# A change to a kernel

A Trainium2 kernel in raw Bass for eight cores. Each change is traced through the code before it is run; then its result is given, and at the end why.

## The inputs

From the reference program:

~~~python
kernel_name = 'mk_seq_preln_d2_jaxref_1024_3ebe4b'
~~~

The reference program's inputs, by name, type and shape, before any split over the cores:

~~~text
L0_attn_x: float32 [8, 2048, 1024]
L0_attn_norm_scale: float32 [1024]
L0_attn_w_in: float32 [1024, 4256]
L0_attn_conv_weight: float32 [4, 2048]
L0_attn_conv_bias: float32 [2048]
L0_attn_A_log: float32 [32]
L0_attn_dt_bias: float32 [32]
L0_attn_w_out: float32 [2048, 1024]
L0_ffn_W1: float32 [4096, 1024]
L0_ffn_b1: float32 [4096]
L0_ffn_W2: float32 [1024, 4096]
L0_ffn_b2: float32 [1024]
L1_attn_Wq: float32 [1024, 1024]
L1_attn_Wk: float32 [1024, 1024]
L1_attn_Wv: float32 [1024, 1024]
L1_attn_Wg: float32 [1024, 1024]
L1_attn_bg: float32 [1024]
L1_attn_Wo: float32 [1024, 1024]
L1_ffn_w_gate: int32 [3072, 1024]
L1_ffn_w_up: int32 [3072, 1024]
L1_ffn_w_down: int32 [1024, 3072]
~~~

## The kernel

This version passes the check below. Parts that the changes do not touch are left out, as marked.

~~~python
from contextlib import ExitStack
import numpy as np
import concourse.bass as bass
import concourse.mybir as mybir
from concourse.bass_utils import run_bass_kernel_spmd
from concourse.alu_op_type import AluOpType as ALU
F32 = mybir.dt.float32
BF16 = mybir.dt.bfloat16
I32 = mybir.dt.int32
AF = mybir.ActivationFunctionType
AX = mybir.AxisListType
D = 1024
T = 2048
DI = 2048
NH = 32
KC = 8
TILE = 512
PHASES = "ABCD"
class Scope:
    def __init__(self, nc, main, prefix):
        self.nc, self.main, self.prefix = nc, main, prefix
        self.stack = ExitStack()
    def sb(self, name, shape, dtype):
        return self.stack.enter_context(self.nc.sbuf_tensor(self.prefix + name, shape, dtype))
    def ps(self, name, shape, dtype):
        return self.stack.enter_context(self.nc.psum_tensor(self.prefix + name, shape, dtype))
    def sems(self, names):
        return {n: self.main.enter_context(self.nc.semaphore(self.prefix + n)) for n in names.split()}
    def close(self):
        self.stack.close()
def phase_A(nc, main, G):
    ntiles = T // TILE
    NQ = 4
    NG = 6
    NS = 8
    NU = 50
    P = Scope(nc, main, "pA_")
    xr, sid, sidb = G["xr"], G["sid"], G["sidb"]
    def ext(name, shape):
        return nc.dram_tensor(name, shape, F32, kind="ExternalInput").ap()
    W = ext("A_W", [NU, 128, 1024])
# ... lines 42 to 50 left out
    wt = nc.dram_tensor("A_wt_scr", [NU, 128, 1024 + 32], BF16).ap()[:, :, 0:1024]
    xn = G["xn0"]
    U = Scope(nc, main, "pAx_")
# ... lines 54 to 60 left out
    sbm = [P.sb(f"sbm{i}", [128, TILE + 4], BF16) for i in range(4)]
    halo = P.sb("halo", [128, 64], BF16)
# ... lines 63 to 77 left out
    BT = P.sb("BT", [128, 256], BF16)
# ... lines 79 to 92 left out
    CE = [P.sb(f"CE{i}", [128, TILE], BF16) for i in range(4)]
    eb = [P.sb(f"eb{i}", [128, TILE], F32) for i in range(2)]
    cvt = eb
    U = Scope(nc, main, "pAu_")
# ... lines 97 to 99 left out
    U = Scope(nc, main, "pAv_")
    xq = [U.sb(f"xq{i}", [128, TILE], BF16) for i in range(4)]
    t1 = [U.sb(f"t1_{i}", [128, TILE], F32) for i in range(2)]
    rms, var = t1
    U.close()
    eps = G["eps"]
    onesD = G["onesD"]
    U = Scope(nc, main, "pAp_")
    bank = [U.ps(f"bank{i}", [128, 512], F32) for i in range(8)]
    U.close()
    U = Scope(nc, main, "pAq_")
    bankb = [U.ps(f"bankb{i}", [128, 1024], BF16) for i in range(8)]
    U.close()
    stat = bank[6:8]
    expb = (bank[0], bank[5])
    gate_first = (3, 4, 5, 0, 2, 3)
    S = P.sems("d_ini d_late d_x0 d_x0b d_x1 d_x2 d_x3 d_c0 d_c1 d_c2 d_c3 d_c4 d_c5 d_c6 d_w0 d_w1 d_w2 d_w3 d_w4 d_w5 d_w6 d_w7 "
               "d_L v_sel v_ini a_eA v_eA a_xq p_st a_ln v_ln v_xn g_res "
               "p_pj a_pj a_cx v_cv a_cv a_dt v_dt p_ms v_ms a_bt p_gt a_gt p_hT v_X v_X2 p_sU v_st a_sb g_dec "
               "d_s0 d_s1 a_ws p_E a_E v_M p_y a_y g_CE v_yg p_w p_o v_o")
    G["ring"] = [S["d_w%d" % k] for k in range(NS)], 16 * NU * ntiles // NS
    def load_piece(e, k):
        if k >= 2:
            e.wait_ge(S["a_ws"], k - 1)
        e.dma_start(ws[k % 2][:], G["B_piece"](k)).then_inc(S["d_s%d" % (k % 2)], 16)
    FIRST, CONV, SCAN = (0, 6, 26, 45), (0, 4, 3, 3), (0, 10, 10, 10)
    AFTER_SCAN = {38: 0, 40: 1, 44: 2, 46: 3, 48: 4, 49: 5}
    def x_tile(i, c):
        return xr[:, c * T + i * TILE:c * T + (i + 1) * TILE]
    CASTS = (0, 2, 6, 10, 18, 24, 34)
    def nth_E(m):
        return 4 + m + max(0, min((m - 1) // 2, 12))
    def nth_eL(p):
        return p if p < 4 else 7 + 3 * (p - 4)
    def out_bank(i, dm):
        return bank[(10 + dm) % 6] if dm < 6 or i == ntiles - 1 else bank[dm]
    def unit_used(n):
        i, u = divmod(n, NU)
        if u < 18:
            return S["p_pj"], 18 * i + u + 1
        if u < 34:
            return S["p_gt"], 16 * i + u - 17
        return S["p_o" if u % 2 else "p_w"], 8 * i + (u - 34) // 2 + 1
    def bcast(ap, shape, axis):
        return ap.unsqueeze(axis).broadcast_to(shape)
    def sp(e):
        xv = xr[:].rearrange("p (c t) -> p c t", c=KC)
        xi = G["x_in"].rearrange("(c p) t -> p c t", p=128)
        e.dma_start(xv[:, 0:4, 0:TILE], xi[:, 0:4, 0:TILE]).then_inc(S["d_x0"], 16)
        e.dma_start(xv[:, 4:8, 0:TILE], xi[:, 4:8, 0:TILE]).then_inc(S["d_x0b"], 16)
        for i in range(ntiles):
            for u in range(NU):
# ... lines 152 to 154 left out
                if u == 18:
# ... lines 156 to 160 left out
                    for l in range(2):
                        for q in range(NQ):
                            e.dma_start(Rh[64 + 2 * q + l:65 + 2 * q + l, :].rearrange("l (h t) -> l h t", h=NH),
                                        Lst[32 * l:32 * l + 32, q * 128:(q + 1) * 128]).then_inc(S["d_L"], 16)
                if u == 24 and i + 1 < ntiles:
                    e.dma_start(xv[:, :, (i + 1) * TILE:(i + 2) * TILE],
# ... lines 167 to 179 left out
    def norm_sums(e, i, j):
        n = 16 * i + j
        if n >= 4:
            e.wait_ge(S["p_st"], n - 3)
        e.activation(xq[n % 4][:], x_tile(i % ntiles, j // 2), AF.Square if j % 2 else AF.Copy).then_inc(S["a_xq"], 1)
    def norm_scales(e, i):
        b = 6 * i
        e.wait_ge(S["p_st"], 16 * i + 15)
        if i > 0:
            e.wait_ge(S["g_res"], 24 * i)
            e.wait_ge(S["v_xn"], 16 * i)
        e.activation(mean[:], stat[0][:, 0:TILE], AF.Copy).then_inc(S["a_ln"], 1)
        e.wait_ge(S["a_ln"], b + 1)
        e.activation(rms[:], mean[:], AF.Square).then_inc(S["a_ln"], 1)
        e.wait_ge(S["v_ln"], 4 * i + 1)
        e.activation(rstd[:], var[:], AF.Ln, bias=eps[:, 0:1]).then_inc(S["a_ln"], 1)
        e.wait_ge(S["a_ln"], b + 3)
        e.activation(rstd[:], rstd[:], AF.Exp, scale=-0.5).then_inc(S["a_ln"], 1)
        e.wait_ge(S["v_ln"], 4 * i + 3)
        e.activation(var[:], var[:], AF.Ln, bias=epsr[:, 0:1]).then_inc(S["a_ln"], 1)
        e.wait_ge(S["a_ln"], b + 5)
        e.activation(var[:], var[:], AF.Exp, scale=-0.5).then_inc(S["a_ln"], 1)
    def plain_scales(e, a):
        n = ntiles + a
        b = 6 * ntiles + 3 * a
        e.wait_ge(S["p_st"], 16 * n + 15)
        e.wait_ge(S["v_xn"], 16 * n)
        e.wait_ge(S["g_res"], 24 * ntiles)
        e.activation(rms[:], stat[0][:, 0:TILE], AF.Square).then_inc(S["a_ln"], 1)
        e.wait_ge(S["v_ln"], 4 * ntiles + a + 1)
        e.activation(rstd[:], var[:], AF.Ln, bias=eps[:, 0:1]).then_inc(S["a_ln"], 1)
        e.wait_ge(S["a_ln"], b + 2)
        e.activation(rstd[:], rstd[:], AF.Exp, scale=-0.5).then_inc(S["a_ln"], 1)
    def sum_piece(e, k):
        e.wait_ge(S["d_s%d" % (k % 2)], 16 * (k // 2 + 1))
        e.activation(ws[k % 2][:], ws[k % 2][:], AF.Abs,
                     accum_out=G["acc"][:, k:k + 1]).then_inc(S["a_ws"], 1)
    def conv_silu(e, i, c):
        n = 16 * i + c
        e.wait_ge(S["v_cv"], 5 * n + 4)
        if i > 0 and c == 0:
            e.wait_ge(S["p_o"], 8 * i)
        e.activation(hb[:, c * TILE:(c + 1) * TILE], cvt[n % 2][:], AF.Silu).then_inc(S["a_cv"], 1)
    def gate_silu(e, i, j):
        n = 16 * i + j
        r = gate_first[j] if j < NG else (j - NG) % 6
        e.wait_ge(S["p_gt"], n + 1)
        if n >= NG:
            e.wait_ge(S["v_yg"], n - NG + 1)
        e.activation(sg[n % NG][:], bank[r][:, 0:TILE], AF.Silu).then_inc(S["a_gt"], 1)
    def exp_L(e, i, p):
        n = 16 * i + p
        e.wait_ge(S["p_E"], 48 * i + nth_eL(p) + 1)
        if n >= 2:
            e.wait_ge(S["g_CE"], n - 1)
        e.activation(eb[n % 2][:], expb[nth_eL(p) % 2][:, 0:TILE], AF.Exp, scale=-1.0).then_inc(S["a_E"], 1)
    def y_out(e, i, b):
        q, k = divmod(b, 4)
        e.wait_ge(S["p_y"], 32 * i + 2 * b + 2)
        dst = hb[:].rearrange("p (j t) -> p j t", j=16)[:, 4 * k:4 * k + 4, q * 128:(q + 1) * 128]
        e.activation(dst, bank[2 + b % 2][:, 0:TILE].rearrange("p (j t) -> p j t", j=4),
                     AF.Copy).then_inc(S["a_y"], 1)
    def state_cast(e, i, q):
        n = 4 * i + q
        e.wait_ge(S["v_st"], 2 * n + 2)
        if n >= 1:
            e.wait_ge(S["p_y"], 8 * n)
        dst = stateb[(n + 1) % 2][:].rearrange("p (j f c) -> p j f c", j=16, f=2)
        src = state[:].rearrange("p (j c) -> p j c", j=16)
        for half in range(2):
            r = slice(64 * half, 64 * half + 64)
            e.activation(dst[r, :, half, :], src[r], AF.Copy).then_inc(S["a_sb"], 1)
    def act(e):
        e.dma_start(scw[:], convT).then_inc(S["d_ini"], 16)
# ... lines 254 to 258 left out
        e.dma_start(shalf[:], halfs).then_inc(S["d_ini"], 16)
        e.wait_ge(S["v_ini"], 1)
        e.wait_ge(S["d_x0"], 16)
        for j in range(16):
# ... lines 263 to 266 left out
        e.wait_ge(S["d_ini"], 112)
        e.activation(negA[:], salog[:], AF.Exp).then_inc(S["a_eA"], 1)
        for i in range(ntiles):
            e.wait_ge(S["p_pj"], 18 * i + 1)
# ... lines 271 to 275 left out
            e.wait_ge(S["a_pj"], 18 * i + 1)
            e.activation(R1[:], R0[:], AF.Abs, bias=sdtb[:, 0:1]).then_inc(S["a_dt"], 1)
            e.wait_ge(S["a_dt"], 7 * i + 2)
            e.activation(R1[:], R1[:], AF.Exp, scale=-1.0).then_inc(S["a_dt"], 1)
            e.wait_ge(S["a_dt"], 7 * i + 3)
            e.activation(R1[:], R1[:], AF.Ln, bias=1.0).then_inc(S["a_dt"], 1)
            e.wait_ge(S["p_pj"], 18 * i + 2)
            if i > 0:
                e.wait_ge(S["g_CE"], 16 * i)
            e.activation(C2[:], bank[1][:, 0:TILE], AF.Copy).then_inc(S["a_pj"], 1)
            for c in range(16):
                n = 16 * i + c
                src = bank[(2 + c) % 6]
                e.wait_ge(S["p_pj"], 18 * i + 3 + c)
                if n >= 4:
                    e.wait_ge(S["v_cv"], 5 * (n - 3))
                e.activation(sbm[n % 4][:, 3:3 + TILE], src[:, 0:TILE], AF.Copy).then_inc(S["a_cx"], 1)
                if n >= 2:
                    e.wait_ge(S["a_cv"], n - 1)
                e.activation(cvt[n % 2][:], src[:, 0:TILE], AF.Identity, scale=scw[:, 4 * c + 3:4 * c + 4],
                             bias=scb[:, c:c + 1]).then_inc(S["a_pj"], 1)
                if c == 1:
                    e.wait_ge(S["v_dt"], 10 * i + 7)
                    if i > 0:
                        e.wait_ge(S["p_E"], 48 * i)
                        e.wait_ge(S["d_L"], 128 * i)
                    e.activation(Lst[0:32, :], R2[:], AF.Copy, scale=-1.0).then_inc(S["a_dt"], 1)
                    e.activation(R1[:], R2[:], AF.Exp).then_inc(S["a_dt"], 1)
                if c == 2:
                    e.wait_ge(S["v_dt"], 10 * i + 9)
                    e.activation(R3[:], R3[:], AF.Exp).then_inc(S["a_dt"], 1)
# ... lines 307 to 350 left out
    def norm_dve(e, i):
        b = 4 * i
        e.wait_ge(S["p_st"], 16 * i + 16)
        e.wait_ge(S["a_ln"], 6 * i + 2)
        e.tensor_tensor(var[:], stat[1][:, 0:TILE], rms[:], ALU.subtract).then_inc(S["v_ln"], 1)
        e.wait_ge(S["a_ln"], 6 * i + 4)
        e.tensor_tensor(rms[:], rstd[:], rstd[:], ALU.mult).then_inc(S["v_ln"], 1)
        e.wait_ge(S["v_ln"], b + 2)
        e.tensor_tensor(var[:], rms[:], var[:], ALU.mult).then_inc(S["v_ln"], 1)
        e.wait_ge(S["a_ln"], 6 * i + 6)
        e.tensor_tensor(stat[1][:, 0:TILE], rstd[:], var[:], ALU.mult).then_inc(S["v_ln"], 1)
        if i > 0:
            e.wait_ge(S["p_gt"], 16 * i)
    def norm_chunk(e, i, c):
        n = 16 * i + 2 * c
        e.tensor_tensor(t1[c % 2][:], x_tile(i, c), stat[0][:, 0:TILE], ALU.subtract).then_inc(S["v_xn"], 1)
        if c == 0:
            e.wait_ge(S["v_ln"], 4 * i + 4)
        e.wait_ge(S["v_xn"], n + 1)
        e.scalar_tensor_tensor(xn[:, c * TILE:(c + 1) * TILE], t1[c % 2][:], snsc[:, c:c + 1], stat[1][:, 0:TILE],
                               ALU.mult, ALU.mult).then_inc(S["v_xn"], 1)
    def plain_dve(e, a, dst):
        n = ntiles + a
        b = 6 * ntiles + 3 * a
        e.wait_ge(S["p_st"], 16 * n + 16)
        e.wait_ge(S["a_ln"], b + 1)
        e.tensor_tensor(var[:], stat[1][:, 0:TILE], rms[:], ALU.subtract).then_inc(S["v_ln"], 1)
        e.wait_ge(S["p_gt"], 16 * ntiles)
        e.wait_ge(S["a_ln"], b + 3)
        for c in range(KC):
            e.tensor_tensor(t1[c % 2][:], x_tile(a, c), stat[0][:, 0:TILE], ALU.subtract).then_inc(S["v_xn"], 1)
            e.wait_ge(S["v_xn"], 16 * n + 2 * c + 1)
            e.tensor_tensor(dst[:, c * TILE:(c + 1) * TILE], t1[c % 2][:], rstd[:], ALU.mult).then_inc(S["v_xn"], 1)
    def add_out(e, i, dm):
        if dm == 0:
            e.wait_ge(S["g_res"], 24 * (i + 1))
        e.wait_ge(S["p_o"], 8 * i + dm + 1)
        e.tensor_tensor(x_tile(i, dm), x_tile(i, dm), out_bank(i, dm)[:, 0:TILE], ALU.add).then_inc(S["v_o"], 1)
# ... lines 389 to 401 left out
                                 zero32[:, 0:1], ALU.mult, ALU.add).then_inc(S["v_dt"], 1)
    def dt_second(e, i):
        e.wait_ge(S["a_dt"], 7 * i + 5)
        e.wait_ge(S["v_dt"], 10 * i + 7)
        e.scalar_tensor_tensor(Lst[32:64, :], R2[:], -1.0, Lst[0:32, :], ALU.mult,
                               ALU.subtract).then_inc(S["v_dt"], 1)
        L4 = R2[:].rearrange("p (q t) -> p q t", q=NQ)
        e.tensor_tensor(R3[:].rearrange("p (q t) -> p q t", q=NQ), L4[:, :, 127:128].broadcast_to([NH, NQ, 128]),
                        L4, ALU.subtract).then_inc(S["v_dt"], 1)
        e.wait_ge(S["a_dt"], 7 * i + 6)
        e4 = R1[:].rearrange("p (q t) -> p q t", q=NQ)
        e.tensor_tensor(eLd[:].rearrange("p (q j) -> p q j", q=NQ), bcast(spick[:], [NH, NQ, 16], 1),
                        e4[:, :, 127:128].broadcast_to([NH, NQ, 16]), ALU.mult).then_inc(S["v_dt"], 1)
    def conv(e, i, c):
        n = 16 * i + c
        b = 5 * n
        src = sbm[n % 4]
        hal = halo[:, 4 * c:4 * c + 3]
        e.tensor_copy(src[:, 0:3], hal).then_inc(S["v_cv"], 1)
        e.wait_ge(S["a_cx"], n + 1)
        e.wait_ge(S["a_pj"], 18 * i + 3 + c)
        for k in range(3):
            e.wait_ge(S["v_cv"], b + 1 + k)
            e.scalar_tensor_tensor(cvt[n % 2][:], src[:, k:k + TILE], scw[:, 4 * c + k:4 * c + k + 1], cvt[n % 2][:],
                                   ALU.mult, ALU.add).then_inc(S["v_cv"], 1)
        e.tensor_copy(hal, src[:, TILE:TILE + 3]).then_inc(S["v_cv"], 1)
    def hT(q, hh):
        return bankb[3 if q == 0 and hh == 1 else 4][:].rearrange("p (j f c) -> p j f c", j=8, f=2)
    def x_out_of_psum(e, i, q, hh):
        n = 4 * i + q
        if hh == 0 and n >= 2:
            e.wait_ge(S["p_y"], 8 * (n - 1))
        e.wait_ge(S["p_hT"], 2 * n + hh + 1)
        xv = Xd[n % 2][:].rearrange("p (j k c) -> p j k c", j=16, k=3)
        dt = msb[:, q * 32 + 16 * hh:q * 32 + 16 * hh + 16].rearrange("p (j f) -> p j f", f=2)
        e.tensor_tensor(xv[:, 8 * hh:8 * hh + 8, 0:3:2, :], hT(q, hh),
                        bcast(dt, [128, 8, 2, 64], 3), ALU.mult).then_inc(S["v_X"], 1)
    def x_decayed(e, i, q, hh):
        n = 4 * i + q
        if hh == 0 and n >= 1:
            e.wait_ge(S["p_sU"], n)
        ed = msb[:, 128 + q * 32 + 16 * hh:128 + q * 32 + 16 * hh + 16].rearrange("p (j f) -> p j f", f=2)
        e.tensor_tensor(X2[:, 1024 * hh:1024 * hh + 1024].rearrange("p (j f c) -> p j f c", j=8, f=2), hT(q, hh),
                        bcast(ed, [128, 8, 2, 64], 3), ALU.mult).then_inc(S["v_X2"], 1)
    def dve(e):
# ... lines 447 to 453 left out
        e.memset(stateb[0][:], 0.0)
        e.memset(stateb[1][:], 0.0).then_inc(S["v_ini"], 1)
        for l in range(2):
            r = slice(32 * l, 32 * l + 32)
            e.tensor_copy(Rh[r, :].rearrange("k (h t) -> k h t", h=NH),
                          bcast(sid[r, r], [32, NH, 128], 2)).then_inc(S["v_sel"], 1)
        e.wait_ge(S["d_ini"], 112)
        e.wait_ge(S["v_ini"], 1)
        norm_dve(e, 0)
        for c in range(KC):
            norm_chunk(e, 0, c)
        e.wait_ge(S["a_eA"], 1)
        e.tensor_scalar(negA[:], negA[:], -1.0, None, ALU.mult, ALU.bypass).then_inc(S["v_eA"], 1)
        e.wait_ge(S["v_eA"], 1)
        for i in range(ntiles):
            dt_first(e, i)
# ... lines 470 to 507 left out
                hj = hb[:, j * TILE:(j + 1) * TILE]
                e.tensor_tensor(hj, hj, sg[(16 * i + j) % NG][:], ALU.mult).then_inc(S["v_yg"], 1)
            if i + 1 < ntiles:
                norm_dve(e, i + 1)
                for c in range(KC):
                    norm_chunk(e, i + 1, c)
                    if c >= 5:
                        add_out(e, i, c - 5)
            else:
                plain_dve(e, 0, xn)
                for dm in range(4):
                    add_out(e, i, dm)
                plain_dve(e, 1, xn1)
            for dm in range(3 if i + 1 < ntiles else 4, KC):
                add_out(e, i, dm)
    def pool(e):
        e.dma_start(wt[0:2], W[0:2]).then_inc(S["d_c0"], 16)
        e.wait_ge(S["d_x0b"], 16)
        e.dma_start(wt[2:6], W[2:6]).then_inc(S["d_c1"], 16)
        e.dma_start(wt[6:10], W[6:10]).then_inc(S["d_c2"], 16)
        e.dma_start(Lst[64:72, :], lrow).then_inc(S["d_late"], 16)
        e.dma_start(slate[:], late).then_inc(S["d_late"], 16)
        e.dma_start(wt[10:18], W[10:18]).then_inc(S["d_c3"], 16)
        for i in range(ntiles):
            for c in range(KC):
                b = 24 * i + 3 * c
                tmp = ptmp[c % 2]
                if c == 0:
                    e.wait_ge(S["a_ln"], 6 * i + 4)
                e.tensor_tensor(tmp[:], x_tile(i, c), mean[:], ALU.subtract).then_inc(S["g_res"], 1)
                e.wait_ge(S["g_res"], b + 1)
                e.tensor_tensor(tmp[:], tmp[:], rstd[:], ALU.mult).then_inc(S["g_res"], 1)
                e.wait_ge(S["g_res"], b + 2)
                e.wait_ge(S["v_xn"], 16 * i + 2 * c + 1)
                e.tensor_tensor(x_tile(i, c), x_tile(i, c), tmp[:], ALU.add).then_inc(S["g_res"], 1)
            if i == 0:
                e.dma_start(wt[18:24], W[18:24]).then_inc(S["d_c4"], 16)
            e.wait_ge(S["a_pj"], 18 * i + 2)
            for pc in range(16):
                m = 16 * i + pc
                q = pc // 4
                n = 4 * i + q
                if pc % 4 == 2:
                    e.wait_ge(S["v_ms"], 2 * i + 1)
                    if n >= 1:
                        e.wait_ge(S["v_st"], 2 * n)
                        e.wait_ge(S["a_sb"], 2 * n)
                    sv = state[:].rearrange("p (j c) -> p j c", j=16)
                    e.tensor_tensor(sv, sv, bcast(msb[:, 256 + 16 * q:272 + 16 * q], [128, 16, 64], 2),
                                    ALU.mult).then_inc(S["g_dec"], 1)
                e.wait_ge(S["a_E"], 48 * i + nth_eL(pc) + 1)
                if m >= 4:
                    e.wait_ge(S["p_y"], 2 * m - 6)
                e.tensor_tensor(CE[m % 4][:].rearrange("p (j t) -> p j t", j=4),
                                eb[m % 2][:].rearrange("p (j t) -> p j t", j=4),
                                bcast(C2[:, q * 128:(q + 1) * 128], [128, 4, 128], 1),
                                ALU.mult).then_inc(S["g_CE"], 1)
                if i == 0 and pc == 0:
                    e.dma_start(wt[24:34], W[24:34]).then_inc(S["d_c5"], 16)
                if i == 0 and pc == 4:
                    e.dma_start(wt[34:50], W[34:50]).then_inc(S["d_c6"], 16)
    def norm_pe(e, i, j):
        e.wait_ge(S["a_xq"], 16 * i + j + 1)
        e.matmul(stat[j % 2][:, 0:TILE], onesD[:], xq[(16 * i + j) % 4][:], start=(j < 2),
                 stop=(j >= 14)).then_inc(S["p_st"], 1)
    def project(e, i, u, dst):
        n = NU * i + u
        e.wait_ge(S["d_w%d" % (n % NS)], 16 * (n // NS + 1))
        for k in range(KC):
            op = e.matmul(dst[:, 0:TILE], ring[n % NS][:, k * 128:(k + 1) * 128], xn[:, k * TILE:(k + 1) * TILE],
                          start=(k == 0), stop=(k == KC - 1))
        return op
    def exp_free(e, i, s):
        if s >= 2:
            e.wait_ge(S["a_E"], 48 * i + s - 1)
    def exponents(e, i, m):
        q, g = divmod(m, 8)
        s = nth_E(m)
        exp_free(e, i, s)
        e.matmul(expb[s % 2][:, 0:TILE], Lst[:, q * 128:(q + 1) * 128], Rh[:, g * 512:(g + 1) * 512],
                 start=True, stop=False)
        e.matmul(expb[s % 2][:, 0:TILE], sidb[:], slate[:], start=False, stop=True).then_inc(S["p_E"], 1)
    def rows_L(e, i, p):
        q, b = divmod(p, 4)
        s = nth_eL(p)
        exp_free(e, i, s)
        for k in range(4):
            j = 4 * b + k
            op = e.matmul(expb[s % 2][:, k * 128:(k + 1) * 128], Rh[0:64, j * 256 + 64:j * 256 + 192],
                          Lst[0:64, q * 128:(q + 1) * 128], start=True, stop=True)
        op.then_inc(S["p_E"], 1)
    def transposes(e, i, q, hh):
        n = 2 * (4 * i + q) + hh
        if q > 0:
            e.wait_ge(S["v_X"], n)
            e.wait_ge(S["v_X2"], n)
        for c in range(8):
            op = e.transpose(bankb[3 if q == 0 and hh == 1 else 4][:, c * 128:(c + 1) * 128],
                             hb[:, (8 * hh + c) * TILE + q * 128:(8 * hh + c) * TILE + (q + 1) * 128], sidb[:])
        op.then_inc(S["p_hT"], 1)
    def pe(e):
        id32 = sid[0:32, 0:32]
        e.wait_ge(S["v_ini"], 1)
        for j in range(16):
            norm_pe(e, 0, j)
        for i in range(ntiles):
            e.wait_ge(S["v_xn"], 16 * (i + 1))
            for u in range(18):
                if u >= 6:
# ... lines 617 to 649 left out
            if i == 0:
                e.wait_ge(S["v_sel"], 2)
                e.wait_ge(S["d_late"], 32)
            for p in range(4):
                rows_L(e, i, p)
            e.wait_ge(S["d_L"], 128 * (i + 1))
            for m in range(32):
                q, g = divmod(m, 8)
# ... lines 658 to 680 left out
                for k in range(2):
# ... lines 682 to 684 left out
                    M = Mb[m % 4]
# ... lines 686 to 717 left out
            for dm in range(KC):
                if i + 1 == ntiles and dm == 4:
                    e.wait_ge(S["v_xn"], 16 * (ntiles + 1))
                    for j in range(16):
                        norm_pe(e, ntiles + 1, j)
                if dm < 6:
                    e.wait_ge(S["a_gt"], 16 * i + 11 + dm)
                elif i + 1 < ntiles:
                    e.wait_ge(S["v_xn"], 16 * (i + 2))
                else:
                    e.wait_ge(S["v_o"], 8 * i + dm - 5)
# ... lines 729 to 740 left out
def norm_tensors(P, G):
    return dict(onesD=G["onesD"], eps=G["eps"], xq=P.sb("xq", [128, 16 * TILE], BF16),
                m2=P.sb("m2", [128, TILE], F32), var=P.sb("var", [128, TILE], F32),
                rstd=P.sb("rstd", [128, TILE], F32), t1=[P.sb(f"t1_{i}", [128, TILE], F32) for i in range(2)])
def norm_cast(e, S, i, j, xr, L, tile=None):
    tile = i if tile is None else tile
    if j == 0 and i > 0:
        e.wait_ge(S["p_st"], 2 * i)
    c = j // 2
    e.activation(L["xq"][:, j * TILE:(j + 1) * TILE], xr[:, c * T + tile * TILE:c * T + (tile + 1) * TILE],
                 AF.Square if j % 2 else AF.Copy).then_inc(S["a_xq"], 1)
def norm_pe(e, S, i, L):
    for half in range(2):
        if half == 0 and i > 0:
            e.wait_ge(S["v_xn"], 16 * i)
        for c in range(KC):
            e.wait_ge(S["a_xq"], 16 * i + 2 * c + half + 1)
            op = e.matmul(L["stat"][half][:, 0:TILE], L["onesD"][:],
                          L["xq"][:, (2 * c + half) * TILE:(2 * c + half + 1) * TILE],
                          start=(c == 0), stop=(c == KC - 1))
        op.then_inc(S["p_st"], 1)
def norm_act(e, S, i, L):
    e.wait_ge(S["p_st"], 2 * i + 1)
    if i > 0:
        e.wait_ge(S["v_var"], i)
    e.activation(L["m2"][:], L["stat"][0][:, 0:TILE], AF.Square).then_inc(S["a_m2"], 1)
    e.wait_ge(S["v_var"], i + 1)
    if i > 0:
        e.wait_ge(S["v_xn"], 16 * i)
    e.activation(L["rstd"][:], L["var"][:], AF.Ln, bias=L["eps"][:, 0:1]).then_inc(S["a_rs"], 1)
    e.wait_ge(S["a_rs"], 2 * i + 1)
    e.activation(L["rstd"][:], L["rstd"][:], AF.Exp, scale=-0.5).then_inc(S["a_rs"], 1)
def norm_dve(e, S, i, xr, L, xn, free, tile=None):
    tile = i if tile is None else tile
    e.wait_ge(S["p_st"], 2 * i + 2)
    e.wait_ge(S["a_m2"], i + 1)
    if i > 0:
        e.wait_ge(S["a_rs"], 2 * i - 1)
    e.tensor_tensor(L["var"][:], L["stat"][1][:, 0:TILE], L["m2"][:], ALU.subtract).then_inc(S["v_var"], 1)
    for c in range(KC):
        xc = xr[:, c * T + tile * TILE:c * T + (tile + 1) * TILE]
        n = 16 * i + 2 * c
        e.tensor_tensor(L["t1"][c % 2][:], xc, L["stat"][0][:, 0:TILE], ALU.subtract).then_inc(S["v_xn"], 1)
        if c == 0:
            e.wait_ge(S["a_rs"], 2 * i + 2)
            if free is not None:
                e.wait_ge(*free)
        e.wait_ge(S["v_xn"], n + 1)
        e.tensor_tensor(xn[:, c * TILE:(c + 1) * TILE], L["t1"][c % 2][:], L["rstd"][:],
                        ALU.mult).then_inc(S["v_xn"], 1)
def phase_B(nc, main, G, before):
    ntiles = T // TILE
    FF = 4096
    NFC = FF // 128
    NS = 8
    NW = 6
    LEAD = 6
    P = Scope(nc, main, "pB_")
    xr = G["xr"]
    b1T = nc.dram_tensor("B_b1T", [128, NFC], F32, kind="ExternalInput").ap()
    b2T = nc.dram_tensor("B_b2T", [128, KC], F32, kind="ExternalInput").ap()
    wt = nc.dram_tensor("B_wt_scr", [32, 128, 2048], BF16).ap()
    P.sb("xn1", [128, KC * TILE], BF16)
    xn = [G["xn0"], G["xn1"]]
    L = norm_tensors(P, G)
# ... lines 806 to 816 left out
    S = P.sems("d_ini d_s0 d_s1 d_s2 d_s3 d_s4 d_s5 d_t0 d_t1 d_t2 d_t3 d_t4 d_t5 d_t6 d_t7 "
               "v_ini v_sc p_sc a_sg v_tn a_xq p_st a_m2 v_var a_rs v_xn p_h a_h p_o v_o")
    d_w, w0 = G["ring"]
    def place(r):
        return ("up", "down")[r // 8 % 2], r // 16, r % 8
    def piece(m):
        kind, h, k = place(m // 2)
        unit = 8 * h + k if kind == "up" else 16 + 2 * k + h
        return G["B_piece"](2 * unit + m % 2)
    def bound(m):
        w = 0 if place(m // 2)[0] == "up" else 1
        return thr[:, w:w + 1]
    def unit_used(n):
        p, r = divmod(n, 32)
        kind, h, k = place(r)
        if kind == "up":
            return S["p_h"], 64 * p + 32 * h + 4 * k + 4
        return S["p_o"], 32 * p + 16 * h + 2 * k + 2
    def load_unit(e, n):
        e.wait_ge(*unit_used(n - NS))
        e.wait_ge(S["d_t%d" % (n % NS)], 64)
        e.dma_start(ring[n % NS][:], wt[n % 32]).then_inc(d_w[n % NS], 16)
    def store_unit(e, n):
        e.wait_ge(S["v_tn"], 2 * n + 2)
        e.dma_start(wt[n], ring[n % NS][:]).then_inc(S["d_t%d" % (n % NS)], 16)
    def bank_free(e, g):
        if g >= 6:
            b, r = divmod(g - 6, 48)
            if r < 32:
                e.wait_ge(S["a_h"], 32 * b + r + 1)
            else:
                e.wait_ge(S["v_o"], 16 * b + r - 32 + 1)
# ... lines 849 to 863 left out
    def signs(e, n):
        for m in (2 * n, 2 * n + 1):
            e.wait_ge(S["d_s%d" % (m % NW)], 16 * (m // NW + 1))
            if m >= 3:
                e.wait_ge(S["v_tn"], m - 2)
            e.activation(wsg[m % 3][:], ws[m % NW][:], AF.Sign, bias=bound(m)).then_inc(S["a_sg"], 1)
    def norm_tile(e, n):
        for j in range(16):
            norm_cast(e, S, n, j, xr, L, (n + 2) % 4)
        norm_act(e, S, n, L)
# ... lines 874 to 896 left out
    def pool(e):
        for sem, v in before:
            e.wait_ge(sem, v)
        for w in range(5):
            e.wait_ge(S["p_h"], (66, 74, 82, 98, 106)[w])
            G["cast_C"](e, w)
    def ternary(e, n):
        if n >= NS:
            e.wait_ge(*unit_used(n - NS))
            e.wait_ge(S["d_t%d" % (n % NS)], 16 * (n // NS))
        for m in (2 * n, 2 * n + 1):
            e.wait_ge(S["a_sg"], m + 1)
            e.scalar_tensor_tensor(ring[n % NS][:, (m % 2) * 1024:(m % 2 + 1) * 1024], ws[m % NW][:], bound(m),
                                   wsg[m % 3][:], ALU.is_gt, ALU.min).then_inc(S["v_tn"], 1)
    def add_down(e, p, r):
# ... lines 912 to 914 left out
        for a in range(2):
# ... lines 916 to 920 left out
            if h == 0:
                e.scalar_tensor_tensor(xc, src, sb2[:, k:k + 1], xc, ALU.add, ALU.add).then_inc(S["v_o"], 1)
            else:
                e.tensor_tensor(xc, xc, src, ALU.add).then_inc(S["v_o"], 1)
    def dve(e):
        for sem, v in before:
            e.wait_ge(sem, v)
        e.memset(onesf[:], 1.0).then_inc(S["v_ini"], 1)
        e.reduce_sum(tot[:], G["acc"][:].rearrange("p (w m) -> p w m", w=2), axis=AX.X).then_inc(S["v_sc"], 1)
        e.wait_ge(S["p_sc"], 1)
# ... lines 931 to 950 left out
    def unit_there(e, n):
        if n < 32:
            e.wait_ge(S["v_tn"], 2 * n + 2)
        else:
            e.wait_ge(d_w[n % NS], w0 + 16 * (n // NS - 3))
    def pe(e):
        for sem, v in before:
            e.wait_ge(sem, v)
        e.wait_ge(S["v_ini"], 1)
        e.wait_ge(S["v_sc"], 1)
        e.matmul(pkm[0][:, 0:2], onesf[:], tot[:], start=True, stop=True).then_inc(S["p_sc"], 1)
        e.wait_ge(S["v_sc"], 2)
        for p in range(2):
            for r in range(32):
# ... lines 965 to 968 left out
                if kind == "up":
                    for g in range(4 * k, 4 * k + 4):
                        b, a = g // 2 % 2, g % 2
                        if p == 1 and r == 0 and b == 0:
                            e.wait_ge(S["v_xn"], 16 * (a + 1))
                        bank_free(e, base + g)
                        for c in range(KC):
# ... lines 976 to 997 left out
def phase_C(nc, main, G, before):
    ntiles = T // TILE
    P = Scope(nc, main, "pC_")
    xr, onesD, eps = G["xr"], G["onesD"], G["eps"]
    W = G["cws"]
    cast = G["S_cast"]
    bgT = nc.dram_tensor("C_bgT", [128, KC], F32, kind="ExternalInput").ap()
# ... lines 1005 to 1010 left out
    KS = P.sb("KS", [128, D], BF16)
# ... lines 1012 to 1018 left out
    U = Scope(nc, main, "pCu_")
    Wk = U.sb("Wk", [128, KC * D], BF16)
    U.close()
    Z = Scope(nc, main, "pCv_")
    zs = Z.sb("zs", [128, KC * TILE], F32)
    U = Scope(nc, main, "pCw_")
# ... lines 1025 to 1027 left out
    U = Scope(nc, main, "pCx_")
# ... lines 1029 to 1034 left out
    S = P.sems("d_bg d_k0 d_k1 d_v0 d_v1 d_q d_g d_o v_ini a_xq p_st a_ln v_ln v_xn "
               "p_kv v_k1 a_k v_k a_v p_acc a_kv p_q v_q1 a_q v_q p_den v_den a_z p_g a_g v_zg p_num v_o2 p_w v_w")
    def x_tile(i, c):
        return xr[:, c * T + i * TILE:c * T + (i + 1) * TILE]
    def xs(i, k):
        if i == 0:
            return xn0[:, k * TILE:(k + 1) * TILE]
        return xn[:, (i * KC + k) * TILE:(i * KC + k + 1) * TILE]
    def half_of(w, h):
        return w[:, 4096 * h:4096 * h + 4096]
    def block(w, k, fc):
        o = (fc // 4) * 4096 + k * 512 + (fc % 4) * 128
        return w[:, o:o + 128]
# ... lines 1048 to 1067 left out
    def norm_sums(e, i, j):
        n = 16 * (i - 1) + j
        if n >= 8:
            e.wait_ge(S["p_st"], n - 7)
        e.activation(xq[n % 8][:], x_tile(i, j // 2), AF.Square if j % 2 else AF.Copy).then_inc(S["a_xq"], 1)
    def norm_scales(e, i):
        e.wait_ge(S["p_st"], 16 * i)
        if i > 1:
            e.wait_ge(S["v_xn"], 16 * (i - 1))
        e.activation(mean[:], stat[0][:, 0:TILE], AF.Copy).then_inc(S["a_ln"], 1)
        e.wait_ge(S["a_ln"], 4 * i - 3)
        e.activation(rstd[:], mean[:], AF.Square).then_inc(S["a_ln"], 1)
        e.wait_ge(S["v_ln"], i)
        e.activation(rstd[:], var[:], AF.Ln, bias=eps[:, 0:1]).then_inc(S["a_ln"], 1)
        e.wait_ge(S["a_ln"], 4 * i - 1)
        e.activation(rstd[:], rstd[:], AF.Exp, scale=-0.5).then_inc(S["a_ln"], 1)
    def act(e):
        for sem, v in before:
            e.wait_ge(sem, v)
        e.wait_ge(S["v_ini"], 1)
        for i in range(ntiles):
            for tc in range(4):
# ... lines 1090 to 1109 left out
        e.wait_ge(S["p_acc"], 4 * ntiles)
        e.wait_ge(S["v_ini"], 2)
        for b in range(3):
            w = 3 if b < 2 else 2
            src = kvb[b][:, 0:130 * w].rearrange("p (j c) -> p j c", c=130)
            for half in range(2):
                r = slice(64 * half, 64 * half + 64)
                dst = KVb[r, 384 * b:384 * b + 128 * w].rearrange("p (j f c) -> p j f c", f=2, c=64)[:, :, half, :]
                e.activation(dst, src[r, :, 65 * half:65 * half + 64], AF.Copy).then_inc(S["a_kv"], 1)
                dst = KS[r, 384 * b:384 * b + 128 * w].rearrange("p (j f c) -> p j f c", f=2, c=64)[:, :, half, :]
                e.activation(dst, src[r, :, 65 * half + 64:65 * half + 65].broadcast_to([64, w, 64]),
# ... lines 1121 to 1141 left out
    def order(kind, j):
        if kind == "q":
            return j
        if kind == "den":
            return 8 + j
        if kind == "g":
            return 16 + max(2 * j - 1, 0)
        if kind == "num":
            return 16 + min(2 * j + 2, 15)
        return 32 + j
    def g_bank(m):
        return bank[order("g", m % 8) % 8]
# ... lines 1154 to 1168 left out
    def norm_var(e, i):
        e.wait_ge(S["p_st"], 16 * i)
        e.wait_ge(S["a_ln"], 4 * i - 2)
        e.tensor_tensor(var[:], stat[1][:, 0:TILE], rstd[:], ALU.subtract).then_inc(S["v_ln"], 1)
    def norm_chunk(e, i, c):
        n = 16 * (i - 1) + 2 * c
        e.tensor_tensor(t1[c % 2][:], x_tile(i, c), mean[:], ALU.subtract).then_inc(S["v_xn"], 1)
        if c == 0:
            e.wait_ge(S["a_ln"], 4 * i)
        e.wait_ge(S["v_xn"], n + 1)
        e.tensor_tensor(xs(i, c), t1[c % 2][:], rstd[:], ALU.mult).then_inc(S["v_xn"], 1)
    def k_elu(e, i, tc, half):
        n = 16 * i + 4 * tc + half
        m = 8 * i + 2 * tc + half
        e.wait_ge(S["p_kv"], n + 1)
        if m >= 3:
            e.wait_ge(S["v_k"], m - 2)
        e.tensor_scalar(et[m % 3][:], rb[n % 3][:, 0:512], 0.0, None, ALU.min, ALU.bypass).then_inc(S["v_k1"], 1)
    def k_out(e, i, tc, half):
        n = 16 * i + 4 * tc + half
        m = 8 * i + 2 * tc + half
        e.wait_ge(S["a_k"], m + 1)
        if i > 0:
            e.wait_ge(S["p_acc"], 4 * (i - 1) + tc + 1)
        e.scalar_tensor_tensor(kt[:, tc * D + half * 512:tc * D + half * 512 + 512], rb[n % 3][:, 0:512], 0.0,
                               et[m % 3][:], ALU.max, ALU.add).then_inc(S["v_k"], 1)
    def dve(e):
        for sem, v in before:
            e.wait_ge(sem, v)
        e.memset(vA[:], 1.0).then_inc(S["v_ini"], 1)
        e.memset(KVb[:], 0.0)
        e.memset(KS[:], 0.0).then_inc(S["v_ini"], 1)
        for i in range(ntiles):
            for tc in range(4):
# ... lines 1203 to 1213 left out
        for i in range(ntiles):
            for fc in range(KC):
# ... lines 1216 to 1218 left out
                if m >= 3:
                    e.wait_ge(S["v_q"], m - 2)
                e.tensor_scalar(et[m % 3][:], src[:, 0:TILE], 0.0, None, ALU.min, ALU.bypass).then_inc(S["v_q1"], 1)
                if fc > 0:
                    q_out(e, i, fc - 1)
# ... lines 1224 to 1243 left out
    def q_out(e, i, fc):
        m = 8 * i + fc
        e.wait_ge(S["a_q"], m + 1)
        if i > 0 and fc == 0:
            e.wait_ge(S["p_w"], 8 * i)
        e.scalar_tensor_tensor(qb[:, fc * TILE:(fc + 1) * TILE], bank[order("q", fc) % 8][:, 0:TILE], 0.0,
                               et[m % 3][:], ALU.max, ALU.add).then_inc(S["v_q"], 1)
    def pool(e):
        for sem, v in before:
            e.wait_ge(sem, v)
        for i in range(4):
            e.wait_ge(S["p_kv"], 12 + 16 * i)
            G["cast_D"](e, i)
    def norm_pe(e, i, j):
        if j == 0 and i > 1:
            e.wait_ge(S["v_ln"], i - 1)
            e.wait_ge(S["a_ln"], 4 * (i - 2) + 1)
        e.wait_ge(S["a_xq"], 16 * (i - 1) + j + 1)
        e.matmul(stat[j % 2][:, 0:TILE], onesD[:], xq[(16 * i + j) % 8][:], start=(j < 2),
                 stop=(j >= 14)).then_inc(S["p_st"], 1)
    def kv_sums(e, i, tc):
        e.wait_ge(S["v_k"], 8 * i + 2 * tc + 2)
        e.wait_ge(S["a_v"], 8 * i + 2 * tc + 2)
        for j in range(8):
            op = e.matmul(kvb[j // 3][:, (j % 3) * 130:(j % 3) * 130 + 130], kt[:, tc * D + j * 128:tc * D + j * 128 + 128],
                          vA[:, tc * 1040 + j * 130:tc * 1040 + j * 130 + 130],
                          start=(i == 0 and tc == 0 and j % 3 == 0), stop=(i == ntiles - 1 and tc == 3),
                          skip_group_check=True)
        op.then_inc(S["p_acc"], 1)
# ... lines 1273 to 1349 left out
def phase_D(nc, main, G, before):
    ntiles = T // TILE
    HID = 3072
    NFC = HID // 128
    NU, ND = 5, 3
    P = Scope(nc, main, "pD_")
# ... lines 1356 to 1359 left out
    L = norm_tensors(P, G)
# ... lines 1361 to 1367 left out
    S = P.sems("d_fin a_xq p_st a_m2 v_var a_rs v_xn "
# ... lines 1369 to 1372 left out
    def bank(n):
        return pkm[n % 6]
    def bank_free(e, n):
        if n >= 6:
            i, r = divmod(n - 6, 56)
            if r >= 48:
                e.wait_ge(S["v_o"], 8 * i + r - 48 + 1)
            elif r % 2 == 0:
                e.wait_ge(S["a_g"], 24 * i + r // 2 + 1)
            else:
                e.wait_ge(S["v_h"], 24 * i + r // 2 + 1)
# ... lines 1384 to 1427 left out
    def pool(e):
        for sem, v in before:
            e.wait_ge(sem, v)
# ... lines 1431 to 1483 left out
def build_fused(phases=PHASES):
    nc = bass.Bass("TRN2", target_bir_lowering=False)
    main = ExitStack()
    P = Scope(nc, main, "")
    x_in = nc.dram_tensor("x_in", [D, T], F32, kind="ExternalInput").ap()
    identf = nc.dram_tensor("identf", [128, 128], F32, kind="ExternalInput").ap()
    x_out = nc.dram_tensor("x_out", [D, T], F32, kind="ExternalOutput").ap()
# ... lines 1491 to 1495 left out
    S = P.sems("d_id v_init d_fin")
    wgu = nc.dram_tensor("D_wgu", [24, 128, 2048], I32, kind="ExternalInput").ap()
    wd = nc.dram_tensor("D_wd", [8, 128, 3072], I32, kind="ExternalInput").ap()
    wgus = nc.dram_tensor("D_wgu_scr", [24, 128, 2048], BF16).ap()
    wds = nc.dram_tensor("D_wd_scr", [8, 128, 3072], BF16).ap()
    cw = nc.dram_tensor("C_W", [5, 2, 128, 4096], F32, kind="ExternalInput").ap()
    cws = nc.dram_tensor("C_W_scr", [5, 2, 128, 4096 + 64], BF16).ap()[:, :, :, 0:4096]
    wB = nc.dram_tensor("B_W", [32, 128, 2048], F32, kind="ExternalInput").ap()
    acc = P.sb("acc", [128, 64], F32)
    S_cast = P.sems("d_cgu d_cd d_cc")
    Z = Scope(nc, main, "")
    xn0 = Z.sb("xn0", [128, KC * TILE], BF16)
    G = dict(xr=xr, xn0=xn0, sid=sid, sidb=sidb, onesD=onesD, eps=eps,
             x_in=x_in, d_id=S["d_id"], x_out=x_out, wgus=wgus, wds=wds, cws=cws, acc=acc, S_cast=S_cast)
    def piece_B(m):
        return wB[m // 2][:, (m % 2) * 1024:(m % 2 + 1) * 1024]
    G["B_piece"] = piece_B
    def cast_C(e, w):
        if w > 0:
            e.wait_ge(S_cast["d_cc"], 16 * w)
        e.dma_start(cws[w], cw[w]).then_inc(S_cast["d_cc"], 16)
    def cast_D(e, i):
        if i > 0:
            e.wait_ge(S_cast["d_cgu"], 16 * i)
        e.dma_start(wgus[6 * i:6 * i + 6], wgu[6 * i:6 * i + 6]).then_inc(S_cast["d_cgu"], 16)
        e.dma_start(wds[2 * i:2 * i + 2], wd[2 * i:2 * i + 2]).then_inc(S_cast["d_cd"], 16)
# ... lines 1522 to 1534 left out
    def _(e):
        e.dma_start(sid[:], identf).then_inc(S["d_id"], 16)
        for part in parts:
            part["sp"](e)
        if "D" not in phases:
            for sem, v in done:
                e.wait_ge(sem, v)
            e.dma_start(x_out.rearrange("(c p) t -> p c t", p=128),
                        xr[:].rearrange("p (c t) -> p c t", c=KC)).then_inc(S["d_fin"], 16)
            e.wait_ge(S["d_fin"], 16)
    @block.scalar
    def _(e):
        e.wait_ge(S["v_init"], 1)
        for part in parts:
            part["act"](e)
    @block.vector
    def _(e):
        e.wait_ge(S["d_id"], 16)
        e.tensor_copy(sidb[:], sid[:])
        e.memset(onesD[:], 1.0 / D)
        e.memset(eps[:], 1e-5).then_inc(S["v_init"], 1)
        e.wait_ge(S["v_init"], 1)
        for part in parts:
            part["dve"](e)
    @block.gpsimd
    def _(e):
        for part in parts:
            part["pool"](e)
    @block.tensor
    def _(e):
        e.wait_ge(S["v_init"], 1)
        for part in parts:
            part["pe"](e)
    main.close()
    return nc
def _units_A(w_in, w_out):
    pad = np.zeros((D, 32), np.float32)
    B, C = w_in[:, 4128:4192], w_in[:, 4192:4256]
    w = np.concatenate([B, w_in[:, 4096:4128], pad, C, C, w_in[:, 2048:4096], w_in[:, 0:2048]], axis=1)
    u1 = w.reshape(KC, 128, 34, 128).transpose(2, 1, 0, 3).reshape(34, 128, 1024)
    u2 = w_out.reshape(2, 8, 128, KC, 128).transpose(3, 0, 2, 1, 4).reshape(16, 128, 1024)
    return np.ascontiguousarray(np.concatenate([u1, u2]))
def _units_B(W1, W2):
    u1 = W1.reshape(16, 2, 128, KC, 128).transpose(0, 4, 1, 3, 2).reshape(16, 128, 2048)
    u2 = W2.reshape(KC, 128, 2, 16, 128).transpose(0, 2, 4, 3, 1).reshape(16, 128, 2048)
    return np.ascontiguousarray(np.concatenate([u1, u2]))
def _units_C(ws):
    return np.ascontiguousarray(np.stack([w.reshape(KC, 128, 2, 512).transpose(2, 1, 0, 3).reshape(2, 128, 4096)
                                          for w in ws]))
def _units_gu(wg, wu):
    w = np.stack([wg, wu]).reshape(2, 24, 128, KC, 128)
    return np.ascontiguousarray(w.transpose(1, 4, 0, 3, 2).reshape(24, 128, 2048))
def _units_d(wd):
    return np.ascontiguousarray(wd.reshape(KC, 128, 24, 128).transpose(0, 3, 2, 1).reshape(KC, 128, 3072))
def _prep_inputs(inputs):
# ... lines 1590 to 1596 left out
    com = dict(
        A_W=_units_A(np.asarray(inputs["L0_attn_w_in"], f32), np.asarray(inputs["L0_attn_w_out"], f32)),
# ... lines 1599 to 1604 left out
        A_late=np.tile(np.where(s > t, f32(-1e30), f32(0)), (1, 4)).astype(f32),
# ... lines 1606 to 1608 left out
        B_W=_units_B(np.asarray(inputs["L0_ffn_W1"], f32), np.asarray(inputs["L0_ffn_W2"], f32)),
        B_b1T=np.ascontiguousarray(np.asarray(inputs["L0_ffn_b1"], f32).reshape(32, 128).T),
        B_b2T=np.ascontiguousarray(np.asarray(inputs["L0_ffn_b2"], f32).reshape(8, 128).T),
        C_W=_units_C([np.asarray(inputs["L1_attn_" + n], f32) for n in ("Wk", "Wv", "Wq", "Wg", "Wo")]),
# ... lines 1613 to 1624 left out
def kernel(**inputs):
    maps = _prep_inputs(inputs)
    nc = build_fused()
    res = run_bass_kernel_spmd(nc, maps, core_ids=list(range(len(maps))))
    out = np.stack([np.ascontiguousarray(r["x_out"].T) for r in res.results])
    return out.astype(np.float32)
~~~

## The check

Each version is built for the chip and then run in the instruction-level simulator with its race detector on. The run must end, and the outputs must be finite and agree with the reference within bounds. A version can fail by a data race, a semaphore race, a deadlock, NaN or inf, wrong values, a read of memory that it has not written, or a refusal by the build. The simulator fills memory that was never written with NaN and refuses most reads of bytes that still belong to an earlier tile. The race detector takes semaphore waits and drains, with what follows from them, as order. Queue order serves between TensorE's matmuls and transposes, except in the row-tile case below; on another engine it does not order a compute instruction's write after an earlier compute instruction's read, whatever the distance. It also counts as data races, when nothing orders them, two engines on one PSUM bank and 32-partition quadrant, reads included; two matmuls from different row tiles of one tiling mode into one bank and quadrant; and two Pool instructions in which different Q7 cores both read or both write the same 16 partitions, the cores being counted from each operand's start partition. A wait on an engine's compute instruction covers its earlier compute instructions. Most reads of SBUF or PSUM bytes last written under another tensor's name are refused, padding included.

## Change 1, to the kernel above

~~~diff
--- before.py
+++ after.py
@@ -114,7 +114,7 @@
     expb = (bank[0], bank[5])
     gate_first = (3, 4, 5, 0, 2, 3)
     S = P.sems("d_ini d_late d_x0 d_x0b d_x1 d_x2 d_x3 d_c0 d_c1 d_c2 d_c3 d_c4 d_c5 d_c6 d_w0 d_w1 d_w2 d_w3 d_w4 d_w5 d_w6 d_w7 "
-               "d_L v_sel v_ini a_eA v_eA a_xq p_st a_ln v_ln v_xn g_res "
+               "d_L v_sel v_ini a_eA v_eA a_xq p_st a_ln v_ln v_xn g_res g_h "
                "p_pj a_pj a_cx v_cv a_cv a_dt v_dt p_ms v_ms a_bt p_gt a_gt p_hT v_X v_X2 p_sU v_st a_sb g_dec "
                "d_s0 d_s1 a_ws p_E a_E v_M p_y a_y g_CE v_yg p_w p_o v_o")
     G["ring"] = [S["d_w%d" % k] for k in range(NS)], 16 * NU * ntiles // NS
@@ -131,6 +131,8 @@
         return 4 + m + max(0, min((m - 1) // 2, 12))
     def nth_eL(p):
         return p if p < 4 else 7 + 3 * (p - 4)
+    def halo_in(i, c):
+        return 32 * i + (c + 1 if c < 4 else 2 * c - 2)
     def out_bank(i, dm):
         return bank[(10 + dm) % 6] if dm < 6 or i == ntiles - 1 else bank[dm]
     def unit_used(n):
@@ -216,7 +218,7 @@
                      accum_out=G["acc"][:, k:k + 1]).then_inc(S["a_ws"], 1)
     def conv_silu(e, i, c):
         n = 16 * i + c
-        e.wait_ge(S["v_cv"], 5 * n + 4)
+        e.wait_ge(S["v_cv"], 3 * n + 3)
         if i > 0 and c == 0:
             e.wait_ge(S["p_o"], 8 * i)
         e.activation(hb[:, c * TILE:(c + 1) * TILE], cvt[n % 2][:], AF.Silu).then_inc(S["a_cv"], 1)
@@ -288,7 +290,7 @@
                 src = bank[(2 + c) % 6]
                 e.wait_ge(S["p_pj"], 18 * i + 3 + c)
                 if n >= 4:
-                    e.wait_ge(S["v_cv"], 5 * (n - 3))
+                    e.wait_ge(S["g_h"], halo_in(i, c))
                 e.activation(sbm[n % 4][:, 3:3 + TILE], src[:, 0:TILE], AF.Copy).then_inc(S["a_cx"], 1)
                 if n >= 2:
                     e.wait_ge(S["a_cv"], n - 1)
@@ -414,17 +416,16 @@
                         e4[:, :, 127:128].broadcast_to([NH, NQ, 16]), ALU.mult).then_inc(S["v_dt"], 1)
     def conv(e, i, c):
         n = 16 * i + c
-        b = 5 * n
+        b = 3 * n
         src = sbm[n % 4]
-        hal = halo[:, 4 * c:4 * c + 3]
-        e.tensor_copy(src[:, 0:3], hal).then_inc(S["v_cv"], 1)
+        e.wait_ge(S["g_h"], halo_in(i, c))
         e.wait_ge(S["a_cx"], n + 1)
         e.wait_ge(S["a_pj"], 18 * i + 3 + c)
         for k in range(3):
-            e.wait_ge(S["v_cv"], b + 1 + k)
+            if k > 0:
+                e.wait_ge(S["v_cv"], b + k)
             e.scalar_tensor_tensor(cvt[n % 2][:], src[:, k:k + TILE], scw[:, 4 * c + k:4 * c + k + 1], cvt[n % 2][:],
                                    ALU.mult, ALU.add).then_inc(S["v_cv"], 1)
-        e.tensor_copy(hal, src[:, TILE:TILE + 3]).then_inc(S["v_cv"], 1)
     def hT(q, hh):
         return bankb[3 if q == 0 and hh == 1 else 4][:].rearrange("p (j f c) -> p j f c", j=8, f=2)
     def x_out_of_psum(e, i, q, hh):
@@ -520,6 +521,20 @@
                 plain_dve(e, 1, xn1)
             for dm in range(3 if i + 1 < ntiles else 4, KC):
                 add_out(e, i, dm)
+    def put_halo(e, i, c):
+        n = 16 * i + c
+        if n >= 4:
+            e.wait_ge(S["v_cv"], 3 * (n - 3))
+        if c < 4 and i > 0:
+            e.wait_ge(S["g_h"], 32 * i)
+        if n == 0:
+            e.wait_ge(S["v_ini"], 1)
+        e.tensor_copy(sbm[n % 4][:, 0:3], halo[:, 4 * c:4 * c + 3]).then_inc(S["g_h"], 1)
+    def keep_halo(e, i, c):
+        n = 16 * i + c
+        e.wait_ge(S["g_h"], halo_in(i, c))
+        e.wait_ge(S["a_cx"], n + 1)
+        e.tensor_copy(halo[:, 4 * c:4 * c + 3], sbm[n % 4][:, TILE:TILE + 3]).then_inc(S["g_h"], 1)
     def pool(e):
         e.dma_start(wt[0:2], W[0:2]).then_inc(S["d_c0"], 16)
         e.wait_ge(S["d_x0b"], 16)
@@ -542,6 +557,12 @@
                 e.tensor_tensor(x_tile(i, c), x_tile(i, c), tmp[:], ALU.add).then_inc(S["g_res"], 1)
             if i == 0:
                 e.dma_start(wt[18:24], W[18:24]).then_inc(S["d_c4"], 16)
+            for c in range(4):
+                put_halo(e, i, c)
+            for c in range(16):
+                keep_halo(e, i, c)
+                if c + 4 < 16:
+                    put_halo(e, i, c + 4)
             e.wait_ge(S["a_pj"], 18 * i + 2)
             for pc in range(16):
                 m = 16 * i + pc
~~~

### Trace

1. The diff, hunk by hunk.
- S gains `g_h`, a new Pool count in phase A.
- `halo_in(i, c)` gives the `g_h` value of one halo put.
- `conv_silu` waits on `v_cv` at 3n+3 instead of 5n+4.
- ACT's write of `sbm[n % 4][:, 3:3 + TILE]` waits `g_h`, not `v_cv`, for n >= 4.
- `conv` loses both halo copies; `b` becomes 3n, with a `g_h` wait added and the k = 0 self wait dropped.
- `put_halo` and `keep_halo` are added; both are Pool `tensor_copy` between `halo` and `sbm`.
- `pool` calls them after the residual loop, before `e.wait_ge(S["a_pj"], 18 * i + 2)`.

2. Does `halo_in` match the issue order? In tile 0 puts 0..3 give 1, 2, 3, 4. The second loop gives keep 0 = 5, put 4 = 6, keep 1 = 7, put 5 = 8, on to keep 11 = 27, put 15 = 28, then keeps 12..15 = 29..32. The formula gives c = 3: 4; c = 4: 6; c = 9: 16 (keep 5 = 15, put 9 = 16); c = 15: 28. A tile adds 12 + 4 + 16 = 32, so 32*i is the right base. Only Pool raises `g_h`, so each threshold names one increment.

3. `v_cv` now rises three times per conv. n = 0 gives 1, 2, 3; n = 17 gives 52, 53, 54; n = 63 ends at 192. `conv_silu` waits 3n+3, the third tap. `put_halo` waits 3(n-3), the third tap of conv n-4: n = 4 waits 3, n = 20 waits 51, which is conv 16's last. Within conv, k = 1 waits b+1 and k = 2 waits b+2, the previous taps, so the in-place `cvt` chain stays ordered. For k = 0 the accumulator comes from ACT, and `e.wait_ge(S["a_pj"], 18 * i + 3 + c)` covers it. Left-out lines could hold another wait on `v_cv`; none is printed.

4. Are conv's source bytes all written? The taps read columns 0..511, 1..512 and 2..513. Columns 0..2 come from `put_halo` (`g_h >= halo_in`), columns 3..514 from ACT (`a_cx >= n + 1`). `keep_halo` reads 512..514, inside ACT's range, after the same `a_cx` wait. Closed.

5. Can ACT overwrite an `sbm` slot while it is read? For n = 4, ACT waits `g_h >= 6`, put 4. That put waited `v_cv >= 3`, so conv 0 has read the slot. Keep 0, at 5, is an earlier Pool compute instruction, and the check takes a wait on a compute instruction as covering that engine's earlier compute instructions. For n = 16, ACT waits 33, put (1,0). It waited `v_cv` 39 (conv 12 finished) and `g_h` 32 (keep (0,12), at 29, included). For n = 63 it waits 96 + 28 = 124; keep (3,11) stands at 123. Closed for the first, a middle and the last trip.

6. Pool against itself, since the Trainium skill says that consecutive Pool instructions are no barrier between Q7 cores. Every new copy starts at partition 0 over 128 partitions, so each core stays on its own 16. Queue order does not serve for write after read, so each pair needs a wait. `keep_halo(i, c)` rewrites `halo[:, 4c:4c+3]` that `put_halo(i, c)` read: `e.wait_ge(S["g_h"], halo_in(i, c))` covers that put. `put_halo(1, c)` reads what keep (0, c) wrote: the wait on 32*i, made for c < 4, precedes puts 4..15 on Pool too. Put n against put n-4 in columns 0..2: conv n-4 waited for the older put, and `v_cv` 3(n-3) follows it. Keep c and put c+4 share a slot but touch columns 512..514 and 0..2. Closed.

7. First contents of `halo`. In tile 0 all puts read the initial value. The lines that set it, probably among the opening lines of `dve`, are left out. The old DVE copy also read `halo` first in tile 0, so DVE-side initialisation is plausible. Pool waits `v_ini` at n = 0, and before that its residual loop waited `v_xn >= 15`, from DVE instructions issued after the whole opening. A DVE memset there is covered either way. `sbm` columns 0..2 are written before any read.

8. Can Pool's new blocking position close a cycle? In tile 0 Pool issues casts `wt[0:18]` and `wt[18:24]` before the halos. Convs 0..15 need units 0..17 only, so all their weights are already on the way. ACT n = 4 needs put 4, which needs keep 0 (`a_cx >= 1`) and `v_cv >= 3`; conv 0 needs `g_h >= 1` and `a_pj >= 3`, all from earlier trips. Put 15 needs conv 11 and keep 11; keep 15 needs `a_cx >= 16`. No term needs the later Pool work of the same tile.

9. The next tile: ACT at n = 16 needs put (1,0), after Pool has finished tile 0's CE products and tile 1's residual loop. The loop needs `a_ln >= 10` and `v_xn` up to 31, which `norm_scales` and `norm_chunk` give at the end of tile 0. PE's tile 1 projections wait `v_xn >= 32` already, and ACT's C2 copy already waits `g_CE >= 16`. `add_out(0, ...)` waits `g_res >= 24`, tile 0's count, reached before the halos. At i = 3 the same holds. `wt[24:34]` and `wt[34:50]` still follow CE products 0 and 4, which need `a_E`, downstream of PE work placed after the 18 projections. No new cycle appears in printed lines, though ACT's scan part is partly left out.

10. Shared storage. `cvt = eb`: Pool reads `eb` in CE products, and ACT's next-tile `cvt` writes follow the C2 wait `g_CE >= 16*i`. Neither changes. The scope "pAx_" opens before `sbm` and may overlay it; its contents are left out. If it holds `xn1`, written by `plain_dve(e, 1, xn1)` at the end of the last tile, could keep (3,15) still be reading `sbm`? The last CE products come after the keeps on Pool, PE's y products use them, and the DVE y gating precedes `plain_dve`. That chain through `g_CE` orders it. Another overlay cannot be settled from the printed lines.

11. Legality and space. Pool `tensor_copy` SBUF to SBUF in bf16 is a listed operation, no PSUM operand is involved, and `[:, 512:515]` fits 516 columns. Phase A's semaphores go from 65 to 66, with 30 in B, 35 in C, 6 printed at the top and D's partly shown list. No tensor is added.

12. Weighing. No fault follows from the printed lines. The riskiest new access is ACT's rewrite of an `sbm` slot that Pool's `keep_halo` and DVE's conv read. It closes by `e.wait_ge(S["g_h"], halo_in(i, c))`, because the put follows the keep and itself waited `v_cv`. The residual risk is an overlay of `sbm` or a stray `v_cv` wait in left-out lines. The forecast is a pass.

Verdict before the run: it passes the check (chance of passing: 85 in 100).

### Result

The version passed the check.

## Why change 1 passed

A near version failed with a data race:

~~~text
RaceCondition: Single-core race (core 0)
WRITE(pA_halo) without proper synchronization with prior op READ(pA_halo) which is Pool instruction #36, but this WRITE is only synchronized with Pool instructions through #33.
Prior Instruction I-7818 :  PL TensorCopy out=[dt.bfloat16@pA_sbm0_set:[[516, 128], [1, 3]]] in=[dt.bfloat16@pA_halo_set:[[64, 128], [1, 3]]]  update:S[pA_g_h]++1
Current Instruction I-7823 :  PL TensorCopy out=[dt.bfloat16@pA_halo_set:[[64, 128], [1, 3]]] in=[dt.bfloat16@pA_sbm0_set+512:[[516, 128], [1, 3]]]  update:S[pA_g_h]++1
~~~

From that version to this one:

~~~diff
--- before.py
+++ after.py
@@ -533,4 +533,5 @@
     def keep_halo(e, i, c):
         n = 16 * i + c
+        e.wait_ge(S["g_h"], halo_in(i, c))
         e.wait_ge(S["a_cx"], n + 1)
         e.tensor_copy(halo[:, 4 * c:4 * c + 3], sbm[n % 4][:, TILE:TILE + 3]).then_inc(S["g_h"], 1)
~~~

The place most likely to break was the reuse of each `halo` slice. `put_halo(i, c)` reads `halo[:, 4 * c:4 * c + 3]` and `keep_halo(i, c)` rewrites it, both on Pool. The check does not let Pool's queue order a write after an earlier read, so a wait must do it. In this version `e.wait_ge(S["g_h"], halo_in(i, c))` at the head of `keep_halo` does. `halo_in` is the exact `g_h` count of that put: 1 for put 0, 6 for put 4, 28 for put 15, with 32 added per tile.

The near version lacks only that line. Its message names the pair: I-7818 copies halo to sbm0 (put 0), and I-7823 copies sbm0 from column 512 back into halo (keep 0). The write was ordered with Pool only through #33, while the read is #36. The `a_cx` wait that remained follows ACT's write; for n = 0 ACT does not wait on `g_h`, so it says nothing about put 0.

The rest closes too: ACT's slot reuse waits for put n, which follows conv n-4 through `v_cv` and the earlier keep on Pool; the next tile's first four puts wait `g_h` 32 * i, ahead of every read of the kept halos in that tile.

On a chip. No chip run of this version is shown, and a pass in the simulator leaves that open.

The trace in hindsight. The forecast was right. Step 6 decided it: it required a wait for each Pool pair and named the very line whose absence raised the near version's race. Recounted: keep 0 is 5, put 4 is 6, put 15 is 28, tile total 32; ACT's wait at n = 63 is 124 and keep (3,11) is 123. Step 7 (first contents of `halo`), step 9 (ACT's scan part) and step 10 (the overlay) rested partly on left-out lines; the pass settles those doubts for the simulator only.

To carry over. When copies move to Pool, check every write after an earlier Pool read of the same bytes for a wait or an explicit drain that covers that read, and recount a wait's threshold from the issue order.
